# A change to a kernel

A Trainium2 kernel in raw Bass. Each change is traced through the code before it is run; then its result is given, and at the end why.

## The inputs

The reference program's inputs, by name, type and shape:

~~~text
x: float32 [100000, 32]
src: int32 [25000]
dst: int32 [25000]
edge_attr_10: float32 [25000, 10]
edge_attr_3: float32 [25000, 3]
edge_weight: float32 [25000]
L0_gnn_W1: float32 [10, 16]
L0_gnn_W2: float32 [16, 896]
L1_gnn_Wq: float32 [4, 32, 32]
L1_gnn_Wk: float32 [4, 32, 32]
L1_gnn_Wv: float32 [4, 32, 32]
L1_gnn_Wout: float32 [32, 32]
~~~

## The kernel

This version passes the check below. Parts that the changes do not touch are left out, as marked.

~~~python
import numpy as np
import concourse.bass as bass
from concourse import mybir
from contextlib import ExitStack
F32 = mybir.dt.float32
I32 = mybir.dt.int32
BF16 = mybir.dt.bfloat16
F16 = mybir.dt.float16
ALU = mybir.AluOpType
ACT = mybir.ActivationFunctionType
AX = mybir.AxisListType.X
P = 128
FEAT = 32
EMB = 10
HID = 16
MOUT = 8
HEADS = 4
EPS = 1e-5
TANH_GAIN = 1.593
PW_S = 0.17677669529663687
PW_V = 0.25
BIG = float(1 << 20)
FAR = 1.0e30
def build_gnn(nc, x, src, dst, attr10, attr3, weight, W1, W2, Wq, Wk, Wv, Wout, out):
    N = x.shape[0]
    E = src.shape[0]
    GA = 7
    T = -(-E // P)
    T = -(-T // (4 * GA)) * (4 * GA)
    TAIL = E - (P - 1) * T
    NG = T // GA
    SC = 4 * MOUT
    VU = 2 * MOUT
    OG = 3 * MOUT
    OUTS = 2 * OG
    ROW = FEAT + MOUT
    NR = 2 * GA
    SLOTS = 6
    UNITS = 5
    KU = SLOTS * VU
    TACT = 3
    NDV = GA - 1
    CH = 7
    NCH = UNITS * GA // CH
    DP = 124
    RPP = N // DP
    DR = -(-RPP // NG)
    ND = NG
    DLAST = RPP - (ND - 1) * DR
    DREM = N - DP * RPP
    assert 0 < TAIL <= T and NG % 2 == 0 and GA % 2 == 1 and NCH % 2 == 1 and T % GA == 0 and 0 < DLAST < DR and DREM <= DP and HEADS == 4
    assert N <= 4 * 25600 and UNITS * GA == CH * NCH
    HALF = T // 2
    CT = 14
    NCHUNK = T // CT
    PAIRS = CT // 2
    HALVES = (range(0, PAIRS // 2), range(PAIRS // 2, PAIRS))
    assert NCHUNK * CT == T and CT % 2 == 0 and HALF <= P and 2 * T <= 512
    NONE_ROW = P * T
    rs = nc.dram_tensor("run_sums", [P * T + P, FEAT], F32, kind="Internal").ap()
    src_cols = nc.dram_tensor("src_by_columns", [T, P], F32, kind="Internal").ap()
    NP = NG // 2
    SLICE1 = {g: d for d, g in enumerate(g for g in range(-1, NG) if g not in (2, 5, 8, 11, 14, 17, 20, 22, 24, 27))}
    GAP = (len(SLICE1), len(SLICE1) + 1)
    SLICE2 = {g: len(SLICE1) + 2 + d for d, g in enumerate(g for g in range(NG) if g % 4 == 1)}
    assert len(SLICE1) + 2 + len(SLICE2) == ND
    MARKS = (0, 10, 18, NG - 2, NG)
    assert all(m in SLICE1 for m in MARKS[1:-1])
    C1 = 5
    LEAD1 = 4
    AHEAD = 23
    LEAD2 = 8
    NPS = NCHUNK - C1
    NB = 4
    BW = NB * GA
    NBLK = NG // NB
    assert NBLK * NB == NG
    assert ND == 2 * NP and 1 < NPS < NP - 1
    ctx = ExitStack()
    with ctx:
        def sb(name, shape, dt=F32):
            return ctx.enter_context(nc.sbuf_tensor(name, shape, dt))
        def pb(name, cols=512):
            return ctx.enter_context(nc.psum_tensor(name, [P, cols], F32))
        def sem(name):
            return ctx.enter_context(nc.semaphore(name))
        def part(area, at, *dims, parts=P):
            n = int(np.prod(dims))
            v = area[0:parts, at:at + n]
            names = "abcd"[:len(dims)]
            return v.rearrange(f"p ({' '.join(names)}) -> p {' '.join(names)}", **dict(zip(names, dims))) \
                if len(dims) > 1 else v
        idx_s = sb("src_index", [P, T], I32)
        idx_d = sb("dst_index", [P, T], I32)
# ... lines 95 to 120 left out
        at = 0
# ... lines 122 to 140 left out
        at = 2 * GA * HID * OG
# ... lines 142 to 161 left out
        at = HEADS * T
# ... lines 163 to 171 left out
        at = 0
# ... lines 173 to 198 left out
        found_f = found_pad[:, :, 0:CT]
        xin = sb("xin", [P, 2, DR, FEAT])
        dcen = sb("dcen", [P, DR, FEAT])
        dsqr = sb("dsqr", [P, DR, FEAT])
# ... lines 203 to 224 left out
        at = 0
# ... lines 226 to 256 left out
        at = 0
# ... lines 258 to 287 left out
        at = 2 * T
        dsum_p = part(small, at, DR, parts=DP)
        at += DR
        drec_p = part(small, at, DR, parts=DP)
        at += DR
        src_sum = part(small, at, GA)
        at += GA
# ... lines 295 to 297 left out
        at = 0
# ... lines 299 to 356 left out
        s_sumB = sem("outputs_summed")
        s_vmix = sem("outputs_read_by_vector")
        s_tanh = sem("gates_ready")
        s_same = sem("segment_flags_spread")
        s_run = sem("running_sums_ready")
        s_runc = sem("running_sums_kept")
        s_rs = sem("running_sums_in_dram")
        s_embB = sem("emb_staged")
        s_embT = sem("emb_turned")
        s_embS = sem("emb_on_sbuf")
        s_hps = sem("hidden_product_ready")
        s_hid = sem("hidden_ready")
        s_xl = [sem("dense_rows_loaded0"), sem("dense_rows_loaded1")]
        s_dcen = sem("dense_centred")
        s_dsq = sem("dense_squared")
        s_dvar = sem("dense_variance_summed")
        s_dstd = sem("dense_deviation_ready")
        s_ddone = sem("dense_rows_ready")
        s_dout = [sem("dense_rows_stored0"), sem("dense_rows_stored1")]
        s_firsts = sem("first_run_sums_gathered")
        s_ends = sem("segment_ends_ready")
        s_endT = sem("segment_ends_turned")
        s_carT = sem("carries_scanned")
        s_car = sem("carries_ready")
        s_fix = sem("fix_rows_ready")
        s_fixd = sem("fix_rows_scattered")
        s_back = sem("running_sums_reloaded")
        s_rsg = [sem(f"sums_gathered{i}") for i in range(LEAD2)]
        s_vb = sem("src_spread")
        s_S = sem("steps_ready")
        s_diff = sem("differences_ready")
        s_cnt = sem("counts_ready")
        s_ridx = sem("sum_rows_found")
        s_dc = sem("dst_centred")
        s_dq = sem("dst_squared")
        s_dv = sem("dst_variance_summed")
        s_bc = sem("src_centred")
# ... lines 394 to 412 left out
        def pieces_of(n):
            return ((0, 112), (112, n))
        def edge_loads(eng, dest, source, s):
            w = 1 if len(source.shape) == 1 else source.shape[1]
            flat = source if w == 1 else source.rearrange("e c -> (e c)")
            for a, b in pieces_of(P - 1):
                v = flat[a * T * w:b * T * w].rearrange("(p n) -> p n", p=b - a)
                eng.dma_start(dest[a:b, 0:T * w], v).then_inc(s, 16)
            v = flat[(P - 1) * T * w:E * w].rearrange("(p n) -> p n", p=1)
            eng.dma_start(dest[P - 1:P, 0:TAIL * w], v).then_inc(s, 16)
        def cols(ap, g, n=GA):
            return ap[:, g * n:(g + 1) * n]
        def past(g, n):
            return g > n
        def fits(g):
            return g < NG
        def spread(ap, axis, dims):
            full = [slice(None)] * (len(ap.shape) + 1)
            full[axis] = None
            return ap[tuple(full)].to_broadcast(dims)
        def tile_read(g, t):
            if t == TACT:
                return None, g + 1
            return g * NDV + ((t if t < TACT else t - 1) + 1), None
        N_LOADS = 2 * 3 + 2 + GA + 3 + 1
        N_STACKS = 3 * SLOTS
        rs_rows = rs[0:P * T, :].rearrange("(p t) f -> p t f", p=P)
        @block.sync
        def _(sp):
# ... lines 442 to 454 left out
            for a, b in pieces_of(P - 1):
                sp.dma_start(dprev_i[a + 1:b + 1, :],
                             dst[a * T:b * T].rearrange("(p n) -> p n", p=b - a)).then_inc(s_prev, 16)
            xrows = x[0:DP * RPP, :].rearrange("(p r) f -> p (r f)", p=DP)
            orows = out[0:DP * RPP, :].rearrange("(p r) f -> p (r f)", p=DP)
            def rows_of(d):
                return DLAST if d == ND - 1 else DR
            def slice_of(rows, d, n):
                return rows[:, d * (DR * FEAT):(d * DR + n) * FEAT]
            def load(d):
                n = rows_of(d)
                if d > 1:
                    sp.wait_ge(s_dout[d % 2], d // 2 * 16)
                sp.dma_start(xin[0:DP, d % 2, 0:n, :].rearrange("p r f -> p (r f)"), slice_of(xrows, d, n)
                             ).then_inc(s_xl[d % 2], 16)
                if n == DLAST:
                    sp.dma_start(xin[0:DREM, d % 2, DLAST, :], x[DP * RPP:N, :]).then_inc(s_xl[d % 2], 16)
            def store(d):
                n = rows_of(d)
                sp.wait_ge(s_ddone, d + 1)
                sp.dma_start(slice_of(orows, d, n), xin[0:DP, d % 2, 0:n, :].rearrange("p r f -> p (r f)")
                             ).then_inc(s_dout[d % 2], 16)
                if n == DLAST:
                    sp.dma_start(out[DP * RPP:N, :], xin[0:DREM, d % 2, DLAST, :]).then_inc(s_dout[d % 2], 16)
            def store_runs(i):
                a, b = MARKS[i] * GA, MARKS[i + 1] * GA
                sp.wait_ge(s_runc, MARKS[i + 1])
                sp.dma_start(rs_rows[:, a:b], run[:, a:b]).then_inc(s_rs, 16)
            load(0)
            load(1)
            sp.wait_ge(s_zero, 1)
            sp.dma_start(rs[NONE_ROW:NONE_ROW + P, :], zero_row).then_inc(s_zeroD, 16)
            sp.wait_ge(s_srcS, 1)
            for a in range(2):
                sp.dma_start(src_cols[a * HALF:(a + 1) * HALF, :], src_turned[:, a, :]).then_inc(s_srcD, 16)
            sp.wait_ge(s_srcD, 32)
            src_flat = src_cols.rearrange("(o t) e -> o (t e)", o=1)
            def spread_src(c):
                rows = src_flat[:, c * (CT * P):(c + 1) * (CT * P)]
                sp.dma_start(vb[:, :], rows.to_broadcast([P, CT * P])).then_inc(s_vb, 16)
            spread_src(0)
            sp.wait_ge(s_w2p, 1)
            for place, which in enumerate((0, 0, 1, 1, 2, 0)):
# ... lines 498 to 500 left out
                sp.dma_start(w_v[rows, :, :], w2v_part[:, which]).then_inc(s_w2, 16)
            for g, d in SLICE1.items():
                store(d)
                load(d + 2)
                if g in MARKS[1:]:
                    store_runs(MARKS.index(g) - 1)
            store_runs(len(MARKS) - 2)
            for c in range(1, C1 + 1):
                sp.wait_ge(s_S, c)
# ... lines 510 to 529 left out
            sp.wait_ge(s_dout[1], 16 * (ND // 2 + 1))
        @block.gpsimd
        def _(pool):
            nc.gpsimd.memset(ident[:], 0.0).then_inc(s_id0, 1)
            nc.gpsimd.iota(row_base[:], [[0, 1]], base=0, channel_multiplier=T).then_inc(s_base, 1)
            nc.gpsimd.iota(no_row_i[:], [[0, 1]], base=NONE_ROW, channel_multiplier=1).then_inc(s_base, 1)
            pool.wait_ge(s_id0, 1)
            nc.gpsimd.affine_select(out=ident[:], in_=ident[:], compare_op=ALU.not_equal, fill=1.0, base=0,
                                    pattern=[[-1, P]], channel_multiplier=1).then_inc(s_id, 1)
            pool.wait_ge(s_id, 1)
            nc.gpsimd.tensor_copy(identb[:], ident[:]).then_inc(s_id, 1)
            def paced(t):
                if t == 10:
                    pool.wait_ge(s_gsb, 1)
                elif t == 11:
                    pool.wait_ge(s_w2p, 1)
                elif t == 12:
                    pool.wait_ge(s_cen, 1)
                elif t == 13:
                    pool.wait_ge(s_h, 1)
                elif t == 14:
                    pool.wait_ge(s_hi, 1)
                elif t == 15:
                    pool.wait_ge(s_lo, 1)
                elif 15 < t < 20:
                    pool.wait_ge(s_turned, t - 15)
                elif t >= 20:
                    pool.wait_ge(s_tens, max(t - AHEAD + 1, (3 * (t - 19) + 3) // 4))
            pool.wait_ge(s_src, 16 * 3)
            pool.wait_ge(s_idx, 1)
            for t in range(T):
                g = t // GA
                if t % GA == 0 and g >= LEAD1:
                    pool.wait_ge(s_cen, g - LEAD1 + 1)
                paced(t)
                for side, idx in enumerate((idx_s, idx_d)):
                    nc.gpsimd.indirect_dma_start(
                        xs[:, t, side, :], None, x, bass.IndirectOffsetOnAxis(ap=idx[:, t:t + 1], axis=0)
                    ).then_inc(s_gath[g % LEAD1], 16)
            pool.wait_ge(s_rs, 16 * (len(MARKS) - 1))
            nc.gpsimd.indirect_dma_start(
                ends[:, 1, :], None, rs, bass.IndirectOffsetOnAxis(ap=rowidx[:, 0:1], axis=0)
            ).then_inc(s_firsts, 16)
            pool.wait_ge(s_fix, 1)
            nc.gpsimd.indirect_dma_start(
                rs, bass.IndirectOffsetOnAxis(ap=rowidx[:, 0:1], axis=0), fixrow[:], None
            ).then_inc(s_fixd, 16)
            pool.wait_ge(s_fixd, 16)
            pool.wait_ge(s_zeroD, 16)
            for t in range(T):
                c, i = t // CT, t % CT
                if i == 0:
                    pool.wait_ge(s_ridx, c + 1)
                elif i % 2 == 0 and c + 1 < NCHUNK:
                    pool.wait_ge(s_cnt, (c + 1) * PAIRS + i // 2)
                g = t // GA
                if t % GA == 0 and g >= LEAD2:
                    pool.wait_ge(s_bc, g - LEAD2 + 1)
                nc.gpsimd.indirect_dma_start(
                    aggr[:, t, :], None, rs, bass.IndirectOffsetOnAxis(ap=ridx[:, t:t + 1], axis=0)
                ).then_inc(s_rsg[g % LEAD2], 16)
            pool.wait_ge(s_dout[0], 16 * (ND // 2))
            pool.wait_ge(s_dout[1], 16 * (ND // 2 + 1))
            for t in range(T):
                if t % GA == 0:
                    pool.wait_ge(s_orow, t // GA + 1)
                nc.gpsimd.indirect_dma_start(
                    out, bass.IndirectOffsetOnAxis(ap=sidx[:, t:t + 1], axis=0), aggr[:, t, :], None,
                    bounds_check=N - 1, oob_is_err=False
                ).then_inc(s_osc, 16)
            pool.wait_ge(s_fix, 2)
            nc.gpsimd.indirect_dma_start(
                out, bass.IndirectOffsetOnAxis(ap=fixidx[:, 0:1], axis=0), fixrow[:], None,
                bounds_check=N - 1, oob_is_err=False
            ).then_inc(s_osc, 16)
            pool.wait_ge(s_osc, 16 * (T + 1))
        @block.scalar
        def _(act):
            act.wait_ge(s_wz, 1)
            loads = []
            def load(dest, source):
                act.dma_start(dest, source).then_inc(s_wl, 16)
                loads.append(1)
            w2_rows = W2.rearrange("j (i u w) -> i u j w", i=7, w=MOUT)
            WA_S, WB_S, WA_G, WB_G, WC, WD, WE = range(7)
# ... lines 615 to 623 left out
            load(wout, Wout)
            assert len(loads) == N_LOADS
            act.wait_ge(s_vsq, 1)
            nc.scalar.activation(length, length2, ACT.Sqrt).then_inc(s_vstd, 1)
# ... lines 628 to 632 left out
            nc.scalar.activation(gu[:, 0, :], sums[0:FEAT, 0:P], ACT.Copy, scale=float(FEAT) ** -0.5)
            nc.scalar.activation(gu[:, 1, :], sums[0:FEAT, P:2 * P], ACT.Copy,
                                 scale=1.0 / HEADS).then_inc(s_gsb, 1)
            act.wait_ge(s_gsb, 1)
            for t in range(4):
                rows = slice(t * FEAT, (t + 1) * FEAT)
                act.dma_start(gbd[rows, t, :], gu[:, 0, :]).then_inc(s_gbd, 16)
                act.dma_start(ubd[rows, t, :], gu[:, 1, :]).then_inc(s_gbd, 16)
            def square(n):
                act.wait_ge(s_cen, n + 1)
                nc.scalar.activation(sqr, cen, ACT.Square).then_inc(s_sq, 1)
                nc.scalar.activation(cen, cen, ACT.Relu).then_inc(s_pos, 1)
            def deviation(n):
                act.wait_ge(s_var, n + 1)
                nc.scalar.activation(stat[:, 2, :], stat[:, 1, :], ACT.Sqrt, bias=eps[:, 0:1],
                                     scale=1.0 / FEAT).then_inc(s_std, 1)
            def dense_square(d):
                act.wait_ge(s_dcen, d + 1)
                nc.scalar.activation(dsqr[0:DP], dcen[0:DP], ACT.Square).then_inc(s_dsq, 1)
            def dense_deviation(d):
                act.wait_ge(s_dvar, d + 1)
                nc.scalar.activation(dstat[0:DP, 2, :], dstat[0:DP, 1, :], ACT.Sqrt, bias=eps[0:DP, 0:1],
                                     scale=1.0 / FEAT).then_inc(s_dstd, 1)
            def stage_emb(n):
                nc.scalar.copy(embB[:], cols(emb, n)).then_inc(s_embB, 1)
            def take_emb(n):
                act.wait_ge(s_embT, n + 1)
                nc.scalar.copy(embT[:], small[0:GA * EMB, 0:P]).then_inc(s_embS, 1)
            def hidden(n, b):
                act.wait_ge(s_hps, n + 1)
                if past(n, 1):
                    act.wait_ge(s_tfree, (n - 1) * NDV)
                nc.scalar.activation(hid[:, b].rearrange("p t j -> p (t j)"), small[:, P:P + GA * HID], ACT.Relu,
                                     scale=2.0 ** 0.5 / (4 * EMB ** 0.5)).then_inc(s_hid, 1)
            def first_parts(n):
                act.wait_ge(s_h, n + 1)
                nc.scalar.copy(stack[:, :, 0:SLOTS:2, :], spread(hflat, 2, [P, UNITS * GA, 3, VU])).then_inc(s_hi, 1)
            def second_parts(n):
                act.wait_ge(s_r1, n + 1)
                nc.scalar.copy(stack[:, :, 1:4:2, :], spread(rest, 2, [P, UNITS * GA, 2, VU])).then_inc(s_mid, 1)
            def turned(n, b, chunks):
                for c in chunks:
                    act.wait_ge(s_turn, n * NCH + (c + 1))
                    nc.scalar.copy(stackT[b][:, c * CH:(c + 1) * CH, :].rearrange("c u e -> c (u e)"),
                                   turn[(b + c) % 2][0:KU, :].bitcast(BF16)[:, 0:CH * P]).then_inc(s_turned, 1)
            def multiply(g, b):
                act.wait_ge(s_tens, g * GA + (TACT + 1))
                if past(g, 0):
                    act.wait_ge(s_sumB, g)
                bank = tens[(b + TACT) % 2][:, :].rearrange("p (a c) -> p a c", a=2)
                for j in range(HID):
                    last = nc.scalar.activation(prod[:, 2 * TACT:2 * TACT + 2, j, :], bank[:, :, j * OG:(j + 1) * OG],
                                                ACT.Copy, scale=hid[:, b, TACT, j:j + 1])
                last.then_inc(s_tact, 1)
            def flags(g, b):
                if past(g, 1):
                    act.wait_ge(s_run, g - 1)
                nc.scalar.copy(sameT[:, b, :, 1:], cols(same, g)[:, None, :].to_broadcast([P, FEAT, GA])
                               ).then_inc(s_same, 1)
            def gates(g):
                act.wait_ge(s_vmix, g + 1)
                nc.scalar.activation(gate[:, 0], outs[:, :, 0:VU], ACT.Tanh).then_inc(s_tanh, 1)
            def keep_run(g, b):
                act.wait_ge(s_run, g + 1)
                nc.scalar.copy(cols(run, g), runT[:, b, :, 1:].rearrange("p f t -> p t f")).then_inc(s_runc, 1)
# ... lines 698 to 712 left out
            def group(k, b):
# ... lines 714 to 724 left out
                if next2:
                    square(g + 2)
                if g in SLICE1:
                    dense_square(SLICE1[g])
                if next1:
                    hidden(g + 1, 1 - b)
                    turned(g + 1, 1 - b, range(2))
                if next2:
                    deviation(g + 2)
                if g in SLICE1:
                    dense_deviation(SLICE1[g])
                if next1:
                    turned(g + 1, 1 - b, range(2, 3))
# ... lines 738 to 756 left out
            def compare(c, pairs):
                of = cols(bias_q, c, CT)
                to = cols(greater, c, CT)
                for i in pairs:
                    act.wait_ge(s_diff, c * PAIRS + (i + 1))
                    bank = found_in[i % 2]
                    for j in range(2):
                        t = 2 * i + j
                        last = nc.scalar.activation(below[:, t % 4], bank[:, j * T:(j + 1) * T], ACT.Sigmoid,
                                                    bias=of[:, t:t + 1], scale=256.0, accum_out=to[:, t:t + 1])
                    last.then_inc(s_cnt, 1)
            for c in range(C1):
                compare(c, range(PAIRS))
                if c < len(GAP):
                    dense_square(GAP[c])
                    dense_deviation(GAP[c])
            def dst_square(j):
                act.wait_ge(s_dc, j + 1)
                nc.scalar.activation(cols(run, j, BW), cols(h1d, j, BW), ACT.Square)
                nc.scalar.activation(cols(h1d, j, BW), cols(h1d, j, BW), ACT.Relu).then_inc(s_dq, 1)
            dst_square(0)
            dst_square(1)
            def src_square(g, b):
                act.wait_ge(s_bc, g + 1)
                if past(g, 1):
                    act.wait_ge(s_bv, g - 1)
                nc.scalar.activation(q1s[:, b], c1s[:, b], ACT.Square)
                nc.scalar.activation(cols(aggr, g), c1s[:, b], ACT.Relu).then_inc(s_bq, 1)
            def stage_rows(g):
                nc.scalar.copy(rows_blk.rearrange("p (t f) -> p t f", f=FEAT), cols(h1d, g)).then_inc(s_hdB, 1)
            def take_turned(g, b):
                act.wait_ge(s_hdT, g + 1)
                if past(g, 1):
                    act.wait_ge(s_q, g - 1)
                nc.scalar.copy(rowsT[:, b, 0, :], turn[0][:, 0:P])
                nc.scalar.copy(rowsT[0:3 * FEAT, b, 1, :], turn[0][0:3 * FEAT, P:2 * P]).then_inc(s_hdS, 1)
# ... lines 793 to 809 left out
            def dst_deviation():
                act.wait_ge(s_dv, NBLK)
                nc.scalar.activation(stat_d[:, 2, :], stat_d[:, 2, :], ACT.Sqrt, bias=eps[:, 0:1],
                                     scale=1.0 / FEAT).then_inc(s_bd, 1)
# ... lines 814 to 828 left out
            def take_sender(g, b):
                act.wait_ge(s_zT, g + 1)
                if past(g, 1):
                    act.wait_ge(s_y, g - 1)
                nc.scalar.copy(zT[:, b, 0, :], turn[b][:, 0:P])
                nc.scalar.copy(zT[0:3 * FEAT, b, 1, :], turn[b][0:3 * FEAT, P:2 * P]).then_inc(s_zS, 1)
# ... lines 835 to 841 left out
            def output_flags(g, b):
                act.wait_ge(s_yfree, g + 1)
                nc.scalar.copy(yflagT[:, b, :, 1:], cols(same, g)[:, None, :].to_broadcast([P, FEAT, GA])
                               ).then_inc(s_yflag, 1)
            def group3(k, b):
                g = k * 2 + b
                output_flags(g, b)
                if fits(g + 4):
                    take_sender(g + 4, b)
# ... lines 851 to 884 left out
            def turn_emb(n):
                pe.wait_ge(s_embB, n + 1)
                if past(n, 0):
                    pe.wait_ge(s_embS, n)
                nc.tensor.transpose(small[0:GA * EMB, 0:P], embB[:].rearrange("p t c -> p (t c)"), ident[:]
                                    ).then_inc(s_embT, 1)
            def hidden_product(n):
                pe.wait_ge(s_embS, n + 1)
                if past(n, 0):
                    pe.wait_ge(s_hid, n)
                nc.tensor.matmul(small[:, P:P + GA * HID], embT[:], w1bd[:], start=True, stop=True).then_inc(s_hps, 1)
            def turn_units(n, b, chunks):
                pe.wait_ge(s_lo, n + 1)
                for c in chunks:
                    if past(n, 0) or c > 1:
                        pe.wait_ge(s_turned, n * NCH + (c - 1))
                    bank = turn[(b + c) % 2][0:KU, :].bitcast(BF16)
                    for i in range(CH):
                        mm = nc.tensor.transpose(bank[:, i * P:(i + 1) * P],
                                                 stack[:, c * CH + i].rearrange("p s c -> p (s c)"), identb[:])
                    mm.then_inc(s_turn, 1)
# ... lines 906 to 922 left out
            def sum_tiles(terms, n, a, b):
                for j in range(n):
                    mm = nc.tensor.matmul(sums[:, a * OUTS:b * OUTS].rearrange("p (c o) -> p c o", o=OG), ident[:],
                                          terms[:, :, j, :], start=(j == 0), stop=(j == n - 1))
                return mm
            def sum_first(g):
                pe.wait_ge(s_half, g + 1)
                if past(g, 0):
                    pe.wait_ge(s_tanh, g)
                    pe.wait_ge(s_vmix, g)
                sum_tiles(first_half, HID // 2, 0, TACT).then_inc(s_sumA, 1)
            def sum_rest(g):
                pe.wait_ge(s_tfree, (g + 1) * NDV)
                pe.wait_ge(s_tact, g + 1)
                sum_tiles(prod[:, 2 * TACT:], HID, TACT, GA).then_inc(s_sumB, 1)
# ... lines 938 to 986 left out
            def cross(n, done):
                pe.wait_ge(s_ends, done + 1)
                if done == 0:
                    pe.wait_ge(s_firsts, 16)
                nc.tensor.transpose(small[0:n, 0:P], ends[:, 0, 0:n], ident[:])
                nc.tensor.transpose(small[0:n, P:2 * P], ends[:, 1, 0:n], ident[:]).then_inc(s_endT, 1)
                pe.wait_ge(s_carT, done + 1)
                nc.tensor.transpose(small[:, 2 * P:2 * P + n], carryT[0:n, 0, :], ident[0:n, 0:n])
                nc.tensor.transpose(small[:, 2 * P + FEAT:2 * P + FEAT + n], carryT[0:n, 1, :],
                                    ident[0:n, 0:n]).then_inc(s_car, 1)
# ... lines 997 to 1002 left out
            def turn_rows(g):
                pe.wait_ge(s_hdB, g + 1)
                if past(g, 0):
                    pe.wait_ge(s_hdS, g)
                nc.tensor.transpose(turn[0][:, 0:P], rows_blk[:, 0:P], ident[:])
                nc.tensor.transpose(turn[0][0:3 * FEAT, P:2 * P], rows_blk[:, P:], ident[:]).then_inc(s_hdT, 1)
            def query(g, b):
                pe.wait_ge(s_hdS, g + 1)
                if past(g, 1):
                    pe.wait_ge(s_qfree, g - 1)
                nc.tensor.matmul(tens[b][:, 0:4 * P], rowsT[:, b, 0, :],
                                 gbd[:, :, :].rearrange("p t e -> p (t e)"), start=True, stop=True)
                nc.tensor.matmul(tens[b][:, 4 * P:GA * P], rowsT[0:3 * FEAT, b, 1, :],
                                 gbd[0:3 * FEAT, 0:3, :].rearrange("p t e -> p (t e)"),
                                 start=True, stop=True).then_inc(s_q, 1)
            def group2(k, b, found):
                g = k * 2 + b
                if fits(g + 1):
                    turn_rows(g + 1)
                query(g, b)
                if found:
                    search(k + C1, HALVES[b])
# ... lines 1025 to 1036 left out
            def turn_sender(g, b):
                pe.wait_ge(s_bq, g + 1)
                if past(g, 1):
                    pe.wait_ge(s_zS, g - 1)
                elif b == 0:
                    pe.wait_ge(s_hdS, NG)
                else:
                    pe.wait_ge(s_cnt, NCHUNK * PAIRS)
                rows = cols(aggr, g).rearrange("p t f -> p (t f)")
                nc.tensor.transpose(turn[b][:, 0:P], rows[:, 0:P], ident[:])
                nc.tensor.transpose(turn[b][0:3 * FEAT, P:2 * P], rows[:, P:], ident[:]).then_inc(s_zT, 1)
            def outputs(g, b):
                pe.wait_ge(s_zS, g + 1)
                if past(g, 1):
                    pe.wait_ge(s_yread, g - 1)
                else:
                    pe.wait_ge(s_qfree, NG)
                nc.tensor.matmul(tens[b][:, 0:4 * P], zT[:, b, 0, :], ubd[:, :, :].rearrange("p t e -> p (t e)"),
                                 start=True, stop=True)
                nc.tensor.matmul(tens[b][:, 4 * P:GA * P], zT[0:3 * FEAT, b, 1, :],
                                 ubd[0:3 * FEAT, 0:3, :].rearrange("p t e -> p (t e)"),
                                 start=True, stop=True).then_inc(s_y, 1)
            def group3(k, b):
                g = k * 2 + b
                if fits(g + 2):
                    outputs(g + 2, b)
                if fits(g + 4):
                    turn_sender(g + 4, b)
# ... lines 1065 to 1081 left out
        def _(dve):
# ... lines 1083 to 1139 left out
            v.drain()
            v.tensor_tensor(goes_on[:, 0:T], goes_on[:, 0:T], first_run[:], ALU.max)
            v.tensor_tensor(fixrow[:, 0:1], crossing[:, 1, 0:1], crossing[:, 2, 0:1], ALU.mult)
            v.drain()
# ... lines 1144 to 1164 left out
            v.drain()
            v.tensor_tensor(unit, unit, spread(length2, 2, [P, T, 3]), ALU.mult)
            dve.wait_ge(s_wl, 16 * N_LOADS)
            v.tensor_scalar(w2s[:, :, 0:2 * MOUT], w2s[:, :, 0:2 * MOUT], PW_S, None, ALU.mult)
# ... lines 1169 to 1173 left out
            for which in range(3):
                for whole, left, parts in ((w2s, w2s_rest, w2s_part), (w2v, w2v_rest, w2v_part)):
                    v.tensor_copy(parts[:, which], whole if which == 0 else left)
                v.drain()
                for whole, left, parts in ((w2s, w2s_rest, w2s_part), (w2v, w2v_rest, w2v_part)):
                    if which < 2:
                        v.tensor_tensor(left, whole if which == 0 else left, parts[:, which], ALU.subtract)
                v.drain()
            v.drain().then_inc(s_w2p, 1)
            def row_sums(k, b):
                n = k * 2 + b
                dve.wait_ge(s_gath[n % LEAD1], (n // LEAD1 + 1) * (16 * NR))
                v.tensor_reduce(stat[:, 0, :], cols(xs, n).rearrange("p t s f -> p (t s) f"), AX, ALU.add)
            def centre(n):
                v.scalar_tensor_tensor(cen, cols(xs, n).rearrange("p t s f -> p (t s) f"), float(FEAT),
                                       spread(stat[:, 0, :], 2, [P, NR, FEAT]), ALU.mult, ALU.subtract
                                       ).then_inc(s_cen, 1)
            def variance(n):
                dve.wait_ge(s_sq, n + 1)
                v.tensor_reduce(stat[:, 1, :], sqr, AX, ALU.add).then_inc(s_var, 1)
            def normalize(n):
# ... lines 1195 to 1200 left out
                v.tensor_tensor(hrow[:, :, 0, :].rearrange("p t (s u) -> p t s u", s=2), ends_of[:, :, :, 0:MOUT],
                                spread(scale_of, 3, [P, GA, 2, MOUT]), ALU.mult)
                for s in range(2):
                    v.tensor_tensor(hrow[:, :, 1:4, s * MOUT:(s + 1) * MOUT].rearrange("p t k u -> p t u k"),
# ... lines 1205 to 1207 left out
                v.tensor_tensor(vprod, hrow[:, :, 1:4, :].rearrange("p t k c -> p t c k"),
                                spread(cols(unit, n), 2, [P, GA, VU, 3]), ALU.mult)
                v.drain()
                v.tensor_reduce(hrow[:, :, 4, :], vprod, AX, ALU.add).then_inc(s_h, 1)
            def first_rest(n):
                dve.wait_ge(s_hi, n + 1)
                v.tensor_tensor(rest, hflat, stack[:, :, 0, :], ALU.subtract).then_inc(s_r1, 1)
            def third_part(n):
                dve.wait_ge(s_mid, n + 1)
                v.tensor_tensor(stack[:, :, SLOTS - 1, :], rest, stack[:, :, 1, :], ALU.subtract).then_inc(s_lo, 1)
            def halve(g):
                v.drain()
                if past(g, 0):
                    dve.wait_ge(s_sumA, g)
                v.tensor_tensor(first_half, prod[:, 0:2 * TACT, 0:HID // 2, :],
                                prod[:, 0:2 * TACT, HID // 2:, :], ALU.add).then_inc(s_half, 1)
            def multiply(g, b, t):
                dve.wait_ge(s_tens, g * GA + (t + 1))
                if t == 0:
                    dve.wait_ge(s_hid, g + 1)
                v.tensor_tensor(
                    prod[:, 2 * t:2 * t + 2],
                    tens[(b + t) % 2][:, :].rearrange("p (a c) -> p a c", a=2)[:, :, 0:HID * OG].rearrange(
                        "p a (j o) -> p a j o", o=OG),
                    hid[:, b, t, :][:, None, :, None].to_broadcast([P, 2, HID, OG]), ALU.mult).then_inc(s_tfree, 1)
            def dense_sums(d, dsum=dstat[0:DP, 0, :]):
                pieces = 1 if d == ND - 1 else 0
                dve.wait_ge(s_xl[d % 2], (d // 2 + 1 + pieces) * 16)
                v.tensor_reduce(dsum, xin[0:DP, d % 2], AX, ALU.add)
            def dense_centre(d, dsum=dstat[0:DP, 0, :]):
                v.scalar_tensor_tensor(dcen[0:DP], xin[0:DP, d % 2], float(FEAT),
                                       spread(dsum, 2, [DP, DR, FEAT]),
                                       ALU.mult, ALU.subtract).then_inc(s_dcen, 1)
            def dense_variance(d):
                dve.wait_ge(s_dsq, d + 1)
                v.tensor_reduce(dstat[0:DP, 1, :], dsqr[0:DP], AX, ALU.add).then_inc(s_dvar, 1)
            def dense_scale(d, drec=dstat[0:DP, 3, :]):
                dve.wait_ge(s_dstd, d + 1)
                v.reciprocal(drec, dstat[0:DP, 2, :])
                v.drain()
                v.scalar_tensor_tensor(dcen[0:DP], dcen[0:DP], 0.0, spread(drec, 2, [DP, DR, FEAT]),
                                       ALU.max, ALU.mult)
            def dense_add(d):
                v.drain()
                v.tensor_tensor(xin[0:DP, d % 2], xin[0:DP, d % 2], dcen[0:DP], ALU.add).then_inc(s_ddone, 1)
            row_sums(0, 0)
            v.drain()
            centre(0)
            dve.wait_ge(s_prev, 32)
            v.tensor_scalar(dpart, dstf[:], float(N), None, ALU.min)
            v.tensor_copy(dstep, dprev_i)
            v.tensor_copy(first_dst[:], dstf[:, 0:1])
            v.drain()
            v.memset(first_dst[0:1, :], -1.0)
            v.tensor_tensor(dstep, dpart, dstep, ALU.subtract)
            v.drain()
            v.tensor_copy(dstep_i, dstep)
            v.drain()
            v.tensor_scalar(dpart_i, dstep_i, 9, None, ALU.arith_shift_right)
            v.drain()
# ... lines 1268 to 1286 left out
            def outputs(g, b):
                dve.wait_ge(s_sumB, g + 1)
                v.tensor_tensor(vmix[:], spread(outs[:, :, VU:OG], 3, [P, GA, MOUT, 3]),
                                spread(cols(unit, g), 2, [P, GA, MOUT, 3]), ALU.mult)
                v.tensor_copy(msgT[:, :, 0:1], runT[:, 1 - b, :, GA:])
                v.drain()
                v.tensor_tensor(vmix[:], vmix[:], outs[:, :, OG:].rearrange("p t (k w) -> p t w k", k=3), ALU.add
                                ).then_inc(s_vmix, 1)
            def messages(g, b):
                dve.wait_ge(s_tanh, g + 1)
                v.tensor_tensor(gate[:, 1], gate[:, 0], spread(cols(wn, g), 2, [P, GA, VU]), ALU.mult)
                v.drain()
                v.tensor_copy(msgT[:, 0:MOUT, 1:].rearrange("p f t -> p t f"), gate[:, 1, :, 0:MOUT])
                v.tensor_tensor(msgT[:, MOUT:, 1:].rearrange("p (w k) t -> p t w k", k=3), vmix[:],
                                spread(gate[:, 1, :, MOUT:], 3, [P, GA, MOUT, 3]), ALU.mult)
                v.drain()
                dve.wait_ge(s_same, g + 1)
                if past(g, 1):
                    dve.wait_ge(s_runc, g - 1)
                v.tensor_tensor_scan(runT[:, b].rearrange("p f t -> p (f t)"),
                                     sameT[:, b].rearrange("p f t -> p (f t)"),
                                     msgT.rearrange("p f t -> p (f t)"), 0.0, ALU.mult, ALU.add).then_inc(s_run, 1)
            dve.wait_ge(s_w2, 16 * N_STACKS)
            dve.wait_ge(s_zeroD, 16)
            def group(k, b):
                g = k * 2 + b
                next1, next2 = fits(g + 1), fits(g + 2)
                multiply(g, b, 0)
                multiply(g, b, 1)
                if next1:
                    normalize(g + 1)
                if next2:
                    row_sums(k + 1, b)
                if g - 1 in SLICE1:
                    dense_scale(SLICE1[g - 1])
                    dense_add(SLICE1[g - 1])
                else:
                    v.drain()
                if next2:
                    centre(g + 2)
                if g in SLICE1:
                    dense_sums(SLICE1[g])
                if next1:
                    first_rest(g + 1)
                if g in SLICE1:
                    v.drain()
                    dense_centre(SLICE1[g])
                multiply(g, b, 2)
                if past(g, 0):
                    outputs(g - 1, 1 - b)
                halve(g)
                if next1:
                    third_part(g + 1)
                if past(g, 0):
                    messages(g - 1, 1 - b)
                if past(g, 0):
# ... lines 1343 to 1345 left out
                if next2:
                    variance(g + 2)
                if g in SLICE1:
                    dense_variance(SLICE1[g])
                multiply(g, b, 6)
            group(0, 0)
# ... lines 1352 to 1359 left out
            def search_steps(c):
                dve.wait_ge(s_vb, (c + 1) * 16)
                if past(c, 0):
                    dve.wait_ge(s_diff, c * PAIRS)
                else:
                    dve.wait_ge(s_sumA, NG)
                v.tensor_scalar(steps[:], vb[:], first_dst[:, 0:1], None, ALU.is_ge).then_inc(s_S, 1)
# ... lines 1367 to 1386 left out
            def cross(n, done, far):
# ... lines 1388 to 1393 left out
                if far:
                    v.memset(endT[0:n, 0, 0:1], -FAR)
                    v.memset(endT[0:n, 1, P - 1:P], -FAR)
                f0, f1 = (farT[0:n, 0], farT[0:n, 1]) if far else (flagT[0:n, 0], flagT[0:n, 1])
                k0, k1 = (farT[0:n, 2], farT[0:n, 3]) if far else (keepT[0:n, 0], keepT[0:n, 1])
                op = ALU.add if far else ALU.mult
                v.tensor_tensor(endT[0:n, 0, 1:P], f0[:, 1:P], small[0:n, 0:P - 1], op)
                v.tensor_tensor(endT[0:n, 1, 0:P - 1], f1[:, 0:P - 1], small[0:n, P + 1:2 * P], op)
                v.drain()
                init = -FAR if far else 0.0
                op1 = ALU.max if far else ALU.add
                v.tensor_tensor_scan(carryT[0:n, 0, :], k0, endT[0:n, 0, :], init, op, op1)
                v.tensor_tensor_scan(carryT[0:n, 1, ::-1], k1[:, ::-1], endT[0:n, 1, ::-1], init, op, op1)
# ... lines 1407 to 1425 left out
            dense_scale(GAP[0], drec_p)
            dense_add(GAP[0])
            dense_sums(GAP[1], dsum_p)
            v.drain()
            dense_centre(GAP[1], dsum_p)
            dense_variance(GAP[1])
            dve.wait_ge(s_back, 16)
            v.tensor_tensor(run[:, :, :], run[:, :, :], spread(is_last_p, 2, [P, T, FEAT]), ALU.mult)
            v.drain()
            for f in range(FEAT):
# ... lines 1436 to 1443 left out
            dense_scale(GAP[1], drec_p)
            dense_add(GAP[1])
            def dst_centre(j):
                at = cols(x1d, j, BW)
                v.tensor_tensor(at, at, cols(run, j, BW), ALU.add)
                v.drain()
                v.tensor_reduce(dst_sum, at, AX, ALU.add)
                v.drain()
                v.scalar_tensor_tensor(cols(h1d, j, BW), at, float(FEAT),
                                       spread(dst_sum, 2, [P, BW, FEAT]),
                                       ALU.mult, ALU.subtract).then_inc(s_dc, 1)
            def dst_variance(j):
                dve.wait_ge(s_dq, j + 1)
                v.tensor_reduce(cols(stat_d[:, 2, :], j, BW), cols(run, j, BW), AX, ALU.add).then_inc(s_dv, 1)
# ... lines 1458 to 1462 left out
            def source_rows(k, b):
                g = k * 2 + b
                dve.wait_ge(s_rsg[g % LEAD2], (g // LEAD2 + 1) * (16 * GA))
                v.tensor_tensor(cols(aggr, g), cols(aggr, g), cols(xs, g)[:, :, 0, :], ALU.add)
                v.drain()
                v.tensor_reduce(src_sum, cols(aggr, g), AX, ALU.add)
                v.drain()
                v.scalar_tensor_tensor(c1s[:, b], cols(aggr, g), float(FEAT),
                                       spread(src_sum, 2, [P, GA, FEAT]), ALU.mult,
                                       ALU.subtract).then_inc(s_bc, 1)
            def group2(k, b, found):
# ... lines 1474 to 1494 left out
                v.tensor_tensor(hprod, tens[b][:, 0:GA * P].rearrange("p (t h f) -> p t h f", t=GA, h=HEADS),
                                spread(cols(aggr, g), 2, [P, GA, HEADS, FEAT]), ALU.mult).then_inc(s_qfree, 1)
                if g in SLICE2:
                    dense_add(SLICE2[g])
# ... lines 1499 to 1505 left out
            def prepare():
                dve.wait_ge(s_bd, 1)
                v.reciprocal(rows_scale, rows_scale)
                v.tensor_scalar(first_far, first_run[:], FAR, -FAR, ALU.mult, ALU.add)
                v.tensor_scalar(last_far, last_run[:], FAR, -FAR, ALU.mult, ALU.add)
                v.tensor_copy(first_run_p, first_run[:])
                v.drain()
                v.tensor_copy(rows_scale_p, rows_scale)
# ... lines 1514 to 1567 left out
            def shares(g, b):
                at = slice(g * GA, (g + 1) * GA)
                v.reciprocal(share[:, b], seg_b[:, :, at])
                v.drain()
                v.tensor_tensor(share[:, b], share[:, b], seg_m[:, :, at], ALU.mult)
# ... lines 1573 to 1615 left out
_INS = ['x', 'src', 'dst', 'edge_attr_10', 'edge_attr_3', 'edge_weight', 'L0_gnn_W1', 'L0_gnn_W2',
        'L1_gnn_Wq', 'L1_gnn_Wk', 'L1_gnn_Wv', 'L1_gnn_Wout']
def kernel(**inputs):
# ... lines 1619 to 1624 left out
    for name in _INS:
        a = _np.ascontiguousarray(inputs[name])
        arrays[f"in_{name}"] = a
        args.append(nc.dram_tensor(f"in_{name}", a.shape, _mybir.dt.from_np(a.dtype), kind="ExternalInput").ap())
    shape = arrays["in_x"].shape
    args.append(nc.dram_tensor("out_dram", shape, _mybir.dt.float32, kind="ExternalOutput").ap())
# ... lines 1631 to 1633 left out
~~~

## The check

Each version is built for the chip and then run in the instruction-level simulator with its race detector on. The run must end, and the outputs must be finite and agree with the reference within bounds. A version can fail by a data race, a semaphore race, a deadlock, NaN or inf, wrong values, a read of memory that it has not written, or a refusal by the build. The simulator fills memory that was never written with NaN and refuses most reads of bytes that still belong to an earlier tile.

## Change 1, to the kernel above

~~~diff
--- before.py
+++ after.py
@@ -64,6 +64,7 @@
     GAP = (len(SLICE1), len(SLICE1) + 1)
     SLICE2 = {g: len(SLICE1) + 2 + d for d, g in enumerate(g for g in range(NG) if g % 4 == 1)}
     assert len(SLICE1) + 2 + len(SLICE2) == ND
+    ND1 = len(SLICE1)
     MARKS = (0, 10, 18, NG - 2, NG)
     assert all(m in SLICE1 for m in MARKS[1:-1])
     C1 = 5
@@ -372,6 +373,8 @@
         s_dvar = sem("dense_variance_summed")
         s_dstd = sem("dense_deviation_ready")
         s_ddone = sem("dense_rows_ready")
+        s_dpos = sem("dense_positive_parts_ready")
+        s_dacc = sem("dense_positive_parts_added")
         s_dout = [sem("dense_rows_stored0"), sem("dense_rows_stored1")]
         s_firsts = sem("first_run_sums_gathered")
         s_ends = sem("segment_ends_ready")
@@ -471,7 +474,10 @@
                     sp.dma_start(xin[0:DREM, d % 2, DLAST, :], x[DP * RPP:N, :]).then_inc(s_xl[d % 2], 16)
             def store(d):
                 n = rows_of(d)
-                sp.wait_ge(s_ddone, d + 1)
+                if d < ND1:
+                    sp.wait_ge(s_dacc, 16 * (d + 1))
+                else:
+                    sp.wait_ge(s_ddone, d - ND1 + 1)
                 sp.dma_start(slice_of(orows, d, n), xin[0:DP, d % 2, 0:n, :].rearrange("p r f -> p (r f)")
                              ).then_inc(s_dout[d % 2], 16)
                 if n == DLAST:
@@ -555,6 +561,11 @@
                     pool.wait_ge(s_turned, t - 15)
                 elif t >= 20:
                     pool.wait_ge(s_tens, max(t - AHEAD + 1, (3 * (t - 19) + 3) // 4))
+            def add_dense(d):
+                pool.wait_ge(s_dpos, d + 1)
+                nc.gpsimd.dma_start(xin[0:DP, d % 2].rearrange("p r f -> p (r f)"),
+                                    dsqr[0:DP].rearrange("p r f -> p (r f)"), accum_op=ALU.add).then_inc(s_dacc, 16)
+            added_after = {(g + 1) * GA + 1 + AHEAD: d for g, d in SLICE1.items() if (g + 1) * GA + 1 + AHEAD < T}
             pool.wait_ge(s_src, 16 * 3)
             pool.wait_ge(s_idx, 1)
             for t in range(T):
@@ -566,6 +577,11 @@
                     nc.gpsimd.indirect_dma_start(
                         xs[:, t, side, :], None, x, bass.IndirectOffsetOnAxis(ap=idx[:, t:t + 1], axis=0)
                     ).then_inc(s_gath[g % LEAD1], 16)
+                if t in added_after:
+                    add_dense(added_after[t])
+            for d in range(ND1):
+                if d not in added_after.values():
+                    add_dense(d)
             pool.wait_ge(s_rs, 16 * (len(MARKS) - 1))
             nc.gpsimd.indirect_dma_start(
                 ends[:, 1, :], None, rs, bass.IndirectOffsetOnAxis(ap=rowidx[:, 0:1], axis=0)
@@ -648,6 +664,8 @@
                                      scale=1.0 / FEAT).then_inc(s_std, 1)
             def dense_square(d):
                 act.wait_ge(s_dcen, d + 1)
+                if 0 < d <= ND1:
+                    act.wait_ge(s_dacc, 16 * d)
                 nc.scalar.activation(dsqr[0:DP], dcen[0:DP], ACT.Square).then_inc(s_dsq, 1)
             def dense_deviation(d):
                 act.wait_ge(s_dvar, d + 1)
@@ -1245,8 +1263,11 @@
                 dve.wait_ge(s_dstd, d + 1)
                 v.reciprocal(drec, dstat[0:DP, 2, :])
                 v.drain()
-                v.scalar_tensor_tensor(dcen[0:DP], dcen[0:DP], 0.0, spread(drec, 2, [DP, DR, FEAT]),
-                                       ALU.max, ALU.mult)
+                at = dsqr if d < ND1 else dcen
+                last = v.scalar_tensor_tensor(at[0:DP], dcen[0:DP], 0.0, spread(drec, 2, [DP, DR, FEAT]),
+                                              ALU.max, ALU.mult)
+                if d < ND1:
+                    last.then_inc(s_dpos, 1)
             def dense_add(d):
                 v.drain()
                 v.tensor_tensor(xin[0:DP, d % 2], xin[0:DP, d % 2], dcen[0:DP], ALU.add).then_inc(s_ddone, 1)
@@ -1319,9 +1340,7 @@
                     row_sums(k + 1, b)
                 if g - 1 in SLICE1:
                     dense_scale(SLICE1[g - 1])
-                    dense_add(SLICE1[g - 1])
-                else:
-                    v.drain()
+                v.drain()
                 if next2:
                     centre(g + 2)
                 if g in SLICE1:
~~~

### Trace

1. The hunks in order.
- `ND1 = len(SLICE1)`: a new constant.
- New semaphores `s_dpos` and `s_dacc`.
- `store(d)`: for `d < ND1` it waits on `s_dacc` at `16 * (d + 1)`; otherwise on `s_ddone` at `d - ND1 + 1`.
- Pool `add_dense(d)`: an accumulating DMA from `dsqr[0:DP]` into `xin[0:DP, d % 2]`, plus the table `added_after`.
- Pool gather loop: calls to `add_dense`, then a loop for the rest.
- Scalar `dense_square(d)`: an added wait on `s_dacc`.
- `dense_scale`: its output goes to `dsqr` for `d < ND1`, incrementing `s_dpos`.
- Vector `group`: `dense_add` is removed and `v.drain()` is always issued.

2. Constants. `SLICE1` has NG+1-10 entries when NG is at least 28. The assert `len(SLICE1) + 2 + len(SLICE2) == ND` with ND = NG then gives 7 entries in `SLICE2`. With `NBLK * NB == NG` that means NG = 28, T = 196 and ND1 = 19. The keys are -1,0,1,3,4,6,7,9,10,12,13,15,16,18,19,21,23,25,26 for d = 0..18. `GAP` is (19, 20) and `SLICE2` holds 21..27.

3. Counts of `s_ddone`. Only `dense_add` increments it, and the printed calls left are for the two `GAP` slices and `SLICE2`. Slice 19 waits for 1, slice 20 for 2, slice 27 for 9. Nine adds remain, so the offsets match.

4. Order in `added_after`. The trip is `(g + 1) * GA + 1 + AHEAD` = 7g+31: g=-1 gives 24 (d=0), g=0 gives 31 (d=1), g=23 gives 192 (d=16). g=25 gives 206, past T, so d=17 and d=18 go to the following loop. Slices are added in order 0..18, each once, which is what `pool.wait_ge(s_dpos, d + 1)` needs.

5. Is `dsqr` overwritten under a DMA's read? For slice d the writers and readers run: the Square under `dense_square`, `dense_variance` reading on vector, `dense_scale` writing, then the DMA reading. `dense_scale` waits `s_dstd`, which follows `s_dvar`, so the reduce has finished. The DMA waits `s_dpos`, attached to the producing instruction. The next Square, of slice d+1, passes `act.wait_ge(s_dacc, 16 * d)` with its own index: slice 1 waits 16, slice 18 waits 288, slice 19 waits 304. `if 0 < d <= ND1` covers the crossing into the old path; slice 20 has no accumulating DMA before it that is not already counted. Closed.

6. Can several DMAs fill `s_dacc` together? The Trainium skill's DMA page warns that two DMAs in flight on one semaphore can satisfy a wait early. Here `add_dense(1)` needs `s_dpos` 2, hence `dense_scale(1)`, hence `s_dstd` 2, hence `dense_square(1)`, which first waited `s_dacc` 16. The same chain holds up to 18, so one accumulating DMA at most is in flight, and 16 per slice is exact.

7. `xin` under the accumulate. The skill's DMA page says that an accumulate reads its destination and writes later, with nothing holding the bytes in between. Other accesses to `xin[:, d % 2]` are the load, which vector waited for through `s_xl`; `dense_sums` and `dense_centre`, which precede `s_dcen`, scalar's Square, `s_dsq`, and finally `s_dpos`; and the store, now behind `sp.wait_ge(s_dacc, 16 * (d + 1))`. The load of d+2 into that half waits `s_dout`. During the add, vector's next slice reads the other half. The bytes are ordered on every side.

8. Operand legality. The destination and source are both fp32 SBUF, 124 partitions, with rows of DR*FEAT contiguous elements. The DMA page ties accumulate to SWDGE, and this is `nc.gpsimd.dma_start`. All DR rows are loaded for d below 27, so slices 0..18 cover written bytes only. No cast occurs.

9. Value. `dense_scale` now leaves max(dcen,0)*drec in `dsqr` and the DMA adds it to x, which is what `dense_add` computed. `dcen` is still read by that instruction; the next write to it, `dense_centre`, comes later on vector after `v.drain()`. `centre(g + 2)` still needs a drain after `row_sums`; the unconditional `v.drain()` supplies it. For slices 19 and up `at` is `dcen`, as before.

10. Does pool block on gathers that vector itself needs? At trip 7g+31 pool waits for `dense_scale(d)` in vector group g+1. Before it that group does `row_sums` for g+3, needing gathers up to trip 7g+27. For g=0: trip 31 against 27. For g=23: group 26 has its last row sums already gathered (n=28 does not exist). The needed gathers are issued already.

11. Does scalar's new wait close a cycle? In group g it waits for slice d-1's add. The nearest preceding key is g-1, so pool must pass trip 7g+24. There `paced` asks `s_tens` for 7g+2 when g is 1 or more: the first two tiles of group g. Vector frees banks with `multiply(g, b, 0)` and 1 before its own `dense_scale`. The `s_cen` gate at trip 7g+21 asks g, met by groups already past.

12. The start, g=0, is tighter. Trip 24 asks max(24-22, (15+3)//4) = 4, so group 0's tile 3 must be produced before slice 0's add, for which scalar waits at `dense_square(1)`. Tile 3 uses tile 1's bank, freed by vector's second multiply, before any new wait. PE's exact placement of tile 3 against `turn_units(1, ...)` is in lines left out; its chunks 0 and 1 need `s_lo` from vector and scalar's `turned` of group 0, not scalar's `turned` of that group. No printed line closes a cycle.

13. The load path: vector's `dense_sums(d)` needs load d, hence store d-2, hence add d-2, two keys or more back, at a trip no later than 7(g-2)+31 = 7g+17. Its pacing asks at most 7g-5 tiles for g above 2, already made. For the first two slices, `load(0)` and `load(1)` run before the loop. `store_runs` waits on `s_runc` stand where they stood.

14. The tail. After trip 195, pool does slices 17 and 18, with vector groups 26 and 27 doing `dense_scale(17)` and `dense_scale(18)`. Scalar's `dense_square(18)` in group 26 waits 288, met by slice 17 after pool's last pacing of 173 tiles. `dense_square(19)` waits 304. Pool then waits for `s_rs`, whose last `store_runs` follows `store(18)`, which needs only slice 18's add. It drains.

15. Weighing. No fault was found. The riskiest access is the DMA's read of `dsqr` beside the next Square, closed by `act.wait_ge(s_dacc, 16 * d)`; that same wait keeps the DMA semaphore unambiguous. The residual doubt is a cycle through group lines left out, chiefly at trip 24. The forecast is that the version passes.

Verdict before the run: it passes the check (chance of passing: 83 in 100).

### Result

The version passed the check. It also gave the right result on a Trainium2 chip.

## Why change 1 passed

A near version deadlocked:

~~~text
DeadlockException: Deadlock detected!
simulate(): machine quiescent with 27 timeline(s) still parked — deadlock:
  core 0 I-10227: parked on SemWait { wait: SyncWait { sync_type: semaphore, id: 173, ant_name: Some("dense_positive_parts_added"), wait_mode: sem_ge_imm, wait_value: Some(16), wait_reg: None }, receive_overhead_ns: 7 }
  core 0 I-103: parked on SemWait { wait: SyncWait { sync_type: semaphore, id: 173, ant_name: Some("dense_positive_parts_added"), wait_mode: sem_ge_imm, wait_value: Some(16), wait_reg: None }, receive_overhead_ns: 0 }
[cut]
~~~

From that version to this one:

~~~diff
--- before.py
+++ after.py
@@ -565,6 +565,6 @@
                 pool.wait_ge(s_dpos, d + 1)
                 nc.gpsimd.dma_start(xin[0:DP, d % 2].rearrange("p r f -> p (r f)"),
-                                    dcen[0:DP].rearrange("p r f -> p (r f)"), accum_op=ALU.add).then_inc(s_dacc, 16)
-            added_after = {(g + 1) * GA + 2 + AHEAD: d for g, d in SLICE1.items() if (g + 1) * GA + 2 + AHEAD < T}
+                                    dsqr[0:DP].rearrange("p r f -> p (r f)"), accum_op=ALU.add).then_inc(s_dacc, 16)
+            added_after = {(g + 1) * GA + 1 + AHEAD: d for g, d in SLICE1.items() if (g + 1) * GA + 1 + AHEAD < T}
             pool.wait_ge(s_src, 16 * 3)
             pool.wait_ge(s_idx, 1)
@@ -665,4 +665,6 @@
             def dense_square(d):
                 act.wait_ge(s_dcen, d + 1)
+                if 0 < d <= ND1:
+                    act.wait_ge(s_dacc, 16 * d)
                 nc.scalar.activation(dsqr[0:DP], dcen[0:DP], ACT.Square).then_inc(s_dsq, 1)
             def dense_deviation(d):
@@ -1252,6 +1254,4 @@
                 v.tensor_reduce(dsum, xin[0:DP, d % 2], AX, ALU.add)
             def dense_centre(d, dsum=dstat[0:DP, 0, :]):
-                if 0 < d <= ND1:
-                    dve.wait_ge(s_dacc, 16 * d)
                 v.scalar_tensor_tensor(dcen[0:DP], xin[0:DP, d % 2], float(FEAT),
                                        spread(dsum, 2, [DP, DR, FEAT]),
@@ -1264,5 +1264,6 @@
                 v.reciprocal(drec, dstat[0:DP, 2, :])
                 v.drain()
-                last = v.scalar_tensor_tensor(dcen[0:DP], dcen[0:DP], 0.0, spread(drec, 2, [DP, DR, FEAT]),
+                at = dsqr if d < ND1 else dcen
+                last = v.scalar_tensor_tensor(at[0:DP], dcen[0:DP], 0.0, spread(drec, 2, [DP, DR, FEAT]),
                                               ALU.max, ALU.mult)
                 if d < ND1:
~~~

It could most easily break as a wait cycle at the first accumulate. `added_after` places slice 0 at trip (0)·7+1+23 = 24, where `paced(24)` asks `s_tens` for max(2, 18//4) = 4. That is group 0's tile 3, in tile 1's bank, freed by `multiply(g, b, 1)`, which vector issues before that group's dense work. The wait on `s_dacc` now sits in scalar's `dense_square`, so vector goes on to `multiply(g, b, 2)`.

In the near version the trip was 25, asking max(3, 21//4) = 5: tile 4, in tile 2's bank. Vector waited `s_dacc` 16 in `dense_centre(1)`, before `multiply(g, b, 2)`. Pool therefore waited for tile 4, tile 4 for that multiply, and vector for pool's add. The message shows two waits on `dense_positive_parts_added` at 16; they are likely vector's and `store(0)`'s, since it names no engine.

Writing the positive part into `dsqr` removed the need for vector to wait before rewriting `dcen`. Either half alone, the earlier trip or the moved wait, is not run. The rule, that an in-order engine must not wait for something behind its own later instruction, comes from the code's issue order.

The trace in hindsight. The forecast was right. Step 12 decided it: trip 24 asks 4 tiles, and tile 3 needs only the second multiply. Steps 5 and 6 correctly close the `dsqr` reuse and the shared count.

Step 10 is false in one place: "For g=23: group 26 has its last row sums already gathered (n=28 does not exist)". For g=23 the vector group is 24 and its row sums are of 26, gathered by trip 188, before trip 192.

Step 12 leaned on left-out lines for tile 3 on TensorE, and step 11 in part on unseen group order. The pass settles both doubts about a deadlock for the simulator, and the right result on the chip settles them for that run.

To carry over. When an add moves to another engine's in-order queue, work out what that queue's pacing demands at the inserted trip, and check that the engine waiting for the add has already issued what meets it.
